# A change to a kernel

A Trainium2 kernel in raw Bass. Each change is traced through the code before it is run; then its result is given, and at the end why.

## The inputs

The reference program's inputs, by name, type and shape:

~~~text
L0_attn_x: float32 [16, 256, 128]
L0_attn_w_qkv: float32 [128, 384]
L0_attn_w_out: float32 [128, 128]
L0_attn_b_out: float32 [128]
L0_attn_proj: float32 [16, 8, 32]
L0_ffn_router_w: float32 [8, 128]
L0_ffn_router_b: float32 [8]
L0_ffn_temperature: float32 [1]
L0_ffn_wg: float32 [8, 128, 256]
L0_ffn_wp: float32 [8, 128, 256]
L0_ffn_wo: float32 [8, 256, 128]
~~~

## The kernel

This version passes the check below. Parts that the changes do not touch are left out, as marked.

~~~python
from contextlib import ExitStack
import concourse.bass as bass
from concourse import mybir
F32 = mybir.dt.float32
F32R = mybir.dt.float32r
I32 = mybir.dt.int32
ALU = mybir.AluOpType
ACT = mybir.ActivationFunctionType
AX_X = mybir.AxisListType.X
P = 128
LN_EPS = 1e-5
DEN_EPS = 1e-6
# ... lines 13 to 16 left out
def build_program(nc, x, wqT, wkT, wv, w_out, b_out, proj, router_wT, router_b, temperature, w_expert, out):
    D = wv.shape[0]
    NT = x.shape[1] // D
    NB = NT // 2
    HEADS, F = 16, proj.shape[1]
    HD = D // HEADS
    E = router_wT.shape[1]
# ... lines 24 to 26 left out
    CH = FEAT // P
    HC = HEADS // CH
    VC = HC * HD
    AUG = VC + HC
    TOPK = 2
    ST = 256
    SLOT_TILES = (NT * P * TOPK - E) // ST + E
    LOOP = 6
    GROUP = 4
    NG = NT // GROUP
    BY_ACT = 2
    LOOP_FROM = 2
    LINKS = 8
# ... lines 40 to 45 stand in the diff
    SPARE = SLOT_TILES * ST
    TOKENS = NT * P
    slots_x = nc.dram_tensor("slots_x", [SLOT_TILES * ST, DX], F32, kind="Internal").ap()
    rows_y = nc.dram_tensor("rows_y", [SLOT_TILES * ST + TOPK * TOKENS, D], F32, kind="Internal").ap()
    with ExitStack() as ctx:
        def sb(name, shape, dt=F32):
            return ctx.enter_context(nc.sbuf_tensor(name, shape, dt))
        def sem(name):
            return ctx.enter_context(nc.semaphore(name))
        ident = sb("ident", [P, P])
        ones = sb("ones", [P, P])
        earlier = sb("earlier", [P, P])
        head_of_row = sb("head_of_row", [P, HEADS])
        chunk_mask = sb("chunk_mask", [P, AUG])
        rank_of_expert = sb("rank_of_expert", [P, E])
        tile_number = sb("tile_number", [P, SLOT_TILES, E])
        scan_keep = sb("scan_keep", [P, E, NT])
        spare_row = sb("spare_row", [P, 2 * SLOT_TILES])
        eps_tile = sb("eps_tile", [P, 1])
        zeros = sb("zeros", [P, 2 * DX])
        acc = sb("acc", [P, NT, D])
        xn = sb("xn", [P, NT, DX])
        xnT = sb("xnT", [P, NT * P])
        wqT_sb, wkT_sb, wv_sb, w_out_sb = (sb(n, [P, D]) for n in ("wqT_sb", "wkT_sb", "wv_sb", "w_out_sb"))
        b_out_sb = sb("b_out_sb", [P, D])
# ... lines 71 to 78 left out
        stats = sb("stats", [P, NT, 6])
        moments = sb("moments", [P, NT, 2])
        std = sb("std", [P, NT])
        rstd = sb("rstd", [P, NT])
        shift = sb("shift", [P, NT])
# ... lines 84 to 94 left out
        W = NT * E
        scores = sb("scores", [P, W])
        row_max, row_sum, row_ln = (sb(n, [P, NT]) for n in ("row_max", "row_sum", "row_ln"))
# ... lines 98 to 101 left out
        gate_sum, gate_inv, best_rank = (sb(n, [P, NT]) for n in ("gate_sum", "gate_inv", "best_rank"))
        top = [sb(f"top{k}", [P, NT]) for k in range(TOPK)]
        chosen = [sb(f"chosen{k}", [P, W]) for k in range(TOPK)]
        is_best, ranked, mask = (sb(n, [P, W]) for n in ("is_best", "ranked", "mask"))
        top_sum, top_inv = sb("top_sum", [P, NT]), sb("top_inv", [P, NT])
        second_weight = sb("second_weight", [P, NT])
        totals, prefix, start = (sb(n, [P, E, NT]) for n in ("totals", "prefix", "start"))
        position, picked = sb("position", [P, W]), [sb(f"picked{k}", [P, W]) for k in range(TOPK)]
        padded_i, tiles_i = sb("padded_i", [P, E], I32), sb("tiles_i", [P, E], I32)
        tiles_f, tiles_end, first_slot = (sb(n, [P, E]) for n in ("tiles_f", "tiles_end", "first_slot"))
        slot_f = [sb(f"slot_f{k}", [P, NT]) for k in range(TOPK)]
        slot_i = [sb(f"slot_i{k}", [P, NT], I32) for k in range(TOPK)]
        past = sb("past", [P, SLOT_TILES, E])
        expert_f = sb("expert_f", [P, SLOT_TILES])
        expert_i = sb("expert_i", [P, SLOT_TILES], I32)
        w_tile = [sb(f"w_tile{i}", [P, 3 * FF]) for i in range(LOOP)]
        x_tile = [sb(f"x_tile{i}", [P, 2, USED]) for i in range(LOOP)]
        w_high = [sb(f"w_high{i}", [P, 2 * FF], F32R) for i in range(2)]
        w_low = [sb(f"w_low{i}", [P, 2 * FF], F32R) for i in range(2)]
        xT_high = [sb(f"xT_high{i}", [P, ST], F32R) for i in range(2)]
# ... lines 122 to 129 stand in the diff
        ND = CH * AUG
        x_landed = [sem(f"x_landed{g}") for g in range(NG)]
        feature_weights_landed, weights_landed, zeros_landed = (
            sem(n) for n in ("feature_weights_landed", "weights_landed", "zeros_landed"))
        zeros_set, consts_set, ident_set, chunk_mask_set = (
            sem(n) for n in ("zeros_set", "consts_set", "ident_set", "chunk_mask_set"))
        stats_done, moments_done, std_done, rstd_done, shift_done = (
            sem(n) for n in ("stats_done", "moments_done", "std_done", "rstd_done", "shift_done"))
        xn_by_dve, xn_by_act = sem("xn_by_dve"), sem("xn_by_act")
        xnT_ready, xnT_copied, scores_ready, base_added = (
            sem(n) for n in ("xnT_ready", "xnT_copied", "scores_ready", "base_added"))
        diag_ready, w_feat_ready, w_feat_copied = sem("diag_ready"), sem("w_feat_ready"), sem("w_feat_copied")
        xT_staged = [sem(f"xT_staged{i}") for i in range(2)]
        z_ready, z_negmax, z_shifted, feat_ready = (
            sem(n) for n in ("z_ready", "z_negmax", "z_shifted", "feat_ready"))
        v_ready, v_copied, kv_ready, kv_masked = (sem(n) for n in ("v_ready", "v_copied", "kv_ready", "kv_masked"))
        qT_ready, qT_copied, nd_ready, den_step, att_ready = (
            sem(n) for n in ("qT_ready", "qT_copied", "nd_ready", "den_step", "att_ready"))
        attT_ready, attT_copied, proj_ready, acc_added = (
            sem(n) for n in ("attT_ready", "attT_copied", "proj_ready", "acc_added"))
        route_step = sem("route_step")
        row_shifted, row_exped, row_summed, row_lned, row_normed = (
            sem(n) for n in ("row_shifted", "row_exped", "row_summed", "row_lned", "row_normed"))
        cols_in, col_maxed, col_summed, col_lned, col_normed, rows_in = (
            sem(n) for n in ("cols_in", "col_maxed", "col_summed", "col_lned", "col_normed", "rows_in"))
        gates_exped, mask_ready, counts_ready, slots_ready, experts_ready = (
            sem(n) for n in ("gates_exped", "mask_ready", "counts_ready", "slots_ready", "experts_ready"))
# ... lines 157 to 164 stand in the diff
            sem(n) for n in ("xT_ready", "up_ready", "relu_done", "hidden_ready", "y_ready", "y_copied"))
        planes_landed = [sem(f"planes_landed{i}") for i in range(PLANES)]
        planes_added, group_added = sem("planes_added"), sem("group_added")
        out_stored = sem("out_stored")
        N_FEATURE_WEIGHTS, N_WEIGHTS = 4, 5
        def routing_tile(j):
            return (j % 2) * NB + j // 2
        def by_tile(t):
            return t[:, :].rearrange("p (i e) -> p i e", e=E)
        def wide(t, n):
            return t[:, :].unsqueeze(2).broadcast_to([P, t.shape[1], n])
        def over_tiles(t, n):
            return t[:, :].unsqueeze(1).broadcast_to([P, n, t.shape[1]])
        def qT_bank(h, route):
            return QT_BANK if h == 0 or route else ROUTE_BANK
        def late(v, n):
            return not isinstance(v, int) or v >= n
        def attend_early(engine, step):
            step(-1, -1, 1, back=False, tail=False, route=True)
            step(0, 0, 0, tail=False, route=True)
            for b in range(1, LOOP_FROM):
                step(b, b // 2, b % 2)
            with engine.Fori(LOOP_FROM // 2, EARLY // 2) as i:
                step(2 * i, i, 0)
                step(2 * i + 1, i, 1)
        def attend_late(step):
            for b in range(EARLY, NB + 1):
# ... lines 192 to 197 stand in the diff
            return t[:, :].rearrange("p (two n) -> p two n", two=2)
        def exists(k):
            return not isinstance(k, int) or k < SLOT_TILES
        def experts(engine, step):
            for k in range(LOOP):
                step(k // LOOP, k % LOOP)
            last = (SLOT_TILES - LOOP + 1) // LOOP
            with engine.Fori(1, last) as q:
                for r in range(LOOP):
                    step(q, r)
            for k in range(LOOP * last, SLOT_TILES):
                step(k // LOOP, k % LOOP)
        block = ctx.enter_context(nc.Block())
        @block.sync
        def _(sp):
            for g in range(NG):
                cols = slice(g * GROUP * D, (g + 1) * GROUP * D)
                sp.dma_start(acc[:, g * GROUP:(g + 1) * GROUP, :].rearrange("p j d -> p (j d)"),
                             x[:, cols]).then_inc(x_landed[g], 16)
            for dst, src in ((wv_sb[:, :], wv), (w_out_sb[:, :], w_out), (b_out_sb[:, :], b_out.broadcast_to([P, D])),
                             (router_b_sb[:, :], router_b.broadcast_to([P, E])),
                             (temp_sb[:, :], temperature.broadcast_to([P, 1]))):
                sp.dma_start(dst, src).then_inc(weights_landed, 16)
            sp.wait_ge(zeros_set, 1)
            ZR = ST * SLOT_TILES // P
            for r in range(0, ZR, 2):
                rows = slots_x.rearrange("(p r) d -> p (r d)", p=P)
                sp.dma_start(rows[:, r * DX:(r + 2) * DX], zeros[:, :]).then_inc(zeros_landed, 16)
            def stage(f_half, par):
                f = 2 * f_half + par
                sp.wait_ge(z_ready, 4 * (f - 1))
                sp.wait_ge(v_ready, f - 1)
                cols = bass.ds(f * (2 * P), 2 * P)
                sp.dma_start(xT_stage[par][:, :], xnT[:, cols]).then_inc(xT_staged[par], 16)
            sp.wait_ge(xnT_copied, NG)
            with sp.Fori(LOOP_FROM // 2, EARLY // 2) as i:
                stage(i, 1)
                stage(i + 1, 0)
            expert_reg = sp.alloc_register("expert_reg")
# ... lines 237 to 243 stand in the diff
            def load_weights(k, q, r):
                sp.reg_load(expert_reg, expert_i[0:1, bass.ds(k, 1)])
                e = bass.ds(sp.snap(expert_reg, min_val=0, max_val=E - 1), 1)
                if late(k, LOOP):
                    sp.wait_ge(y_ready, k - LOOP + 1)
                sp.dma_start(w_tile[r][:, :], w_expert[e, :, :].rearrange("a p n -> (a p) n"))\
                    .then_inc(w_landed[r], 16)
            def expert_step(q, r):
                weights, rows = ahead(LOOP - 1, q, r), ahead(4, q, r)
                if exists(weights[0]) and late(weights[0], LOOP):
                    load_weights(*weights)
                if exists(rows[0]):
                    load_rows(*rows)
            sp.wait_ge(experts_ready, 1)
            for k in range(LOOP):
                load_weights(*ahead(k, 0, 0))
            for i in range(2):
                sp.wait_ge(scattered[i], 16 * NT * TOPK // 2)
# ... lines 262 to 269 stand in the diff
                    sp.wait_ge(group_added, g - PLANES + 1)
                cols = slice(g * GROUP * D, (g + 1) * GROUP * D)
                for k in range(TOPK):
                    sp.dma_start(y_plane[k][g % PLANES][:, :], planes[k, :, cols]).then_inc(planes_landed[g % PLANES], 16)
            def store_group(g):
                sp.wait_ge(group_added, g + 1)
                sp.wait_ge(acc_added, GROUP // 2 * (g + 1))
                cols = slice(g * GROUP * D, (g + 1) * GROUP * D)
                sp.dma_start(out[:, cols], acc[:, g * GROUP:(g + 1) * GROUP, :].rearrange("p j d -> p (j d)"))\
                    .then_inc(out_stored, 16)
            for g in range(PLANES):
                load_planes(g)
            for g in range(NG):
                if g + PLANES < NG:
                    load_planes(g + PLANES)
                store_group(g)
            sp.wait_ge(out_stored, 16 * NG)
        @block.gpsimd
        def _(pool):
            def row_after(k):
                pool.iota(xn[:, :, D], pattern=[[1, NT]], base=SPARE + k * TOKENS, channel_multiplier=NT,
                          allow_small_or_imprecise_dtypes=True).then_inc(meta_set, 1)
            pool.memset(zeros[:, :], 0.0).then_inc(zeros_set, 1)
            pool.memset(xn[:, :, D:DX], 0.0).then_inc(zeros_set, 1)
# ... lines 294 to 303 left out
                               pattern=[[-1, P]], channel_multiplier=1).then_inc(ident_set, 1)
            pool.affine_select(out=head_of_row[:, :], in_=head_of_row[:, :], compare_op=ALU.is_ge, fill=0.0, base=0,
                               pattern=[[-HD, HEADS]], channel_multiplier=1).then_inc(zeros_set, 1)
            pool.affine_select(out=earlier[:, :], in_=earlier[:, :], compare_op=ALU.is_ge, fill=0.0, base=-1,
                               pattern=[[1, P]], channel_multiplier=-1).then_inc(consts_set, 1)
            pool.wait_ge(zeros_set, 7)
            pool.affine_select(out=head_of_row[:, :], in_=head_of_row[:, :], compare_op=ALU.is_ge, fill=0.0,
                               base=HD - 1, pattern=[[HD, HEADS]], channel_multiplier=-1).then_inc(ident_set, 1)
            row_after(0)
            pool.iota(spare_row[:, :], pattern=[[P, 2 * SLOT_TILES]], base=0, channel_multiplier=1,
                      allow_small_or_imprecise_dtypes=True).then_inc(consts_set, 1)
            pool.memset(scan_keep[:, :, 0:1], 0.0).then_inc(consts_set, 1)
            pool.iota(rank_of_expert[:, :], pattern=[[-1, E]], base=E, channel_multiplier=0,
# ... lines 317 to 331 stand in the diff
                pool.wait_ge(slots_ready, k + 1)
                if k == 1:
                    for i in range(2):
                        pool.wait_ge(scattered[i], 16 * NT // 2)
                    row_after(1)
                    pool.tensor_copy(in_token_order(xn, D + 1), in_routing_order(second_weight)).then_inc(meta_set, 1)
                    pool.wait_ge(meta_set, 3)
                for j in range(NT):
                    i = routing_tile(j)
# ... lines 341 to 356 stand in the diff
                                   y_plane[1][g % PLANES][:, :], ALU.add).then_inc(planes_added, 1)
        CONSTS = 9
        @block.tensor
        def _(pe):
            def feature_weights():
                pe.wait_ge(diag_ready, 1)
                diag = proj_diag[:, :, :].rearrange("p h f -> p (h f)")
                pe.matmul(bank[2][:, :], wkT_sb[:, :], diag, start=True, stop=True).then_inc(w_feat_ready, 1)
                pe.matmul(bank[3][:, :], wqT_sb[:, :], diag, start=True, stop=True).then_inc(w_feat_ready, 1)
            def keep_warm(n, free_bank):
                for _ in range(n):
                    pe.matmul(bank[free_bank][:, 0:P], ones[:, :], ones[:, :], start=True, stop=True)
            def transposes(g):
                if g >= 2:
                    pe.wait_ge(xnT_copied, g - 1)
                pe.wait_ge(xn_by_dve, g + 1)
                pe.wait_ge(xn_by_act, g + 1)
                for t in range(GROUP):
                    mm = pe.transpose(bank[g % 2][:, t * P:(t + 1) * P], xn[:, g * GROUP + t, 0:D], ident[:, :])
                mm.then_inc(xnT_ready, 1)
            def router(g):
                pe.wait_ge(xnT_copied, g + 1)
                for t in range(GROUP):
                    j = g * GROUP + t
# ... lines 381 to 388 left out
            for g in range(NG):
# ... lines 390 to 399 left out
            def z(n, f, f_half, par):
                if n == 0 and not isinstance(f, int):
                    pe.wait_ge(xT_staged[par], 16 * (f_half + par - LOOP_FROM // 2))
                if late(f, 1):
                    pe.wait_ge(z_shifted, 4 * f + n - 3)
                pe.matmul(bank[Z_BANK + n][:, :], xT(f, par, n % 2), w_feat[:, n // 2, :],
                          start=True, stop=True).then_inc(z_ready, 1)
            def v(f, par):
                if late(f, 1):
# ... lines 409 to 413 left out
            def kv(b, par):
                pe.wait_ge(feat_ready, 4 * b + 2)
                pe.wait_ge(v_copied, b + 1)
                if late(b, 1):
                    pe.wait_ge(att_ready, b)
                if isinstance(b, int) and b == EARLY:
                    pe.wait_ge(y_copied, SLOT_TILES)
# ... lines 421 to 425 left out
            def qT(h, b, par, route):
# ... lines 427 to 432 left out
                elif late(b, 2):
# ... lines 434 to 461 left out
            def route_link(n):
                part = n % 5
                if n < 0:
                    router(NG - 1)
# ... lines 466 to 483 left out
            def step(b, b_half, par, front=True, back=True, tail=True, route=False):
                f, f_half, f_par = b + 1, b_half + par, 1 - par
                link = LINKS * f if route else None
                if front:
                    z(0, f, f_half, f_par)
                elif back:
                    keep_warm(6, ROUTE_BANK)
                if route:
                    route_link(link - 1)
                if front:
                    z(1, f, f_half, f_par)
                if route:
                    for n in range(3):
                        route_link(link + n)
                    z(2, f, f_half, f_par)
                    route_link(link + 3)
                    route_link(link + 4)
                    z(3, f, f_half, f_par)
                    route_link(link + 5)
                    route_link(link + 6)
                if front:
                    v(f, f_par)
                if back:
                    kv(b, par)
                if tail:
                    attention_T(b - 1)
                if not front and back:
                    keep_warm(3, ROUTE_BANK)
                if back:
                    qT(0, b, par, route)
                if front and not route:
                    z(2, f, f_half, f_par)
                if back:
                    qT(1, b, par, route)
                if route and back:
                    route_link(link + LINKS)
                if front and not route:
                    z(3, f, f_half, f_par)
                if tail:
                    project(b - 1, last=not back, route=route)
                if not front and back:
                    keep_warm(3, Z_BANK)
                if back:
                    numden(b, par)
            pe.wait_ge(xnT_copied, NG)
            pe.wait_ge(w_feat_copied, 2)
            attend_early(pe, step)
            def rows_T(k, q, r):
                pe.wait_ge(rows_landed[r], 16 * (q + 1))
                if late(k, 2):
                    pe.wait_ge(xT_low_ready, k - 1)
                for t in range(2):
                    mm = pe.transpose(bank[r % 2][:, t * P:(t + 1) * P], x_tile[r][:, t, 0:D], ident[:, :])
                mm.then_inc(xT_ready, 1)
            def up(k, q, r):
# ... lines 539 to 541 left out
                if late(k, 2):
# ... lines 543 to 551 left out
            def down(k, q, r):
                pe.wait_ge(hidden_ready, k + 1)
                if late(k, 2):
                    pe.wait_ge(y_copied, k - 1)
                for t in range(2):
                    for c in range(FC):
                        at = 2 * FF + c * D
                        mm = pe.matmul(bank[6 + r % 2][:, t * D:(t + 1) * D], hidden[r % 2][:, c, t * P:(t + 1) * P],
                                       w_tile[r][:, at:at + D], start=(c == 0), stop=(c == FC - 1))
                mm.then_inc(y_ready, 1)
            def expert_step(q, r):
                if exists(ahead(2, q, r)[0]):
                    rows_T(*ahead(2, q, r))
                if exists(ahead(1, q, r)[0]):
                    up(*ahead(1, q, r))
                down(*ahead(0, q, r))
            pe.wait_ge(v_copied, EARLY + 1)
            pe.wait_ge(z_shifted, 4 * (EARLY + 1))
            pe.wait_ge(acc_added, EARLY - 1)
            pe.wait_ge(att_ready, EARLY)
# ... lines 572 to 574 left out
            experts(pe, expert_step)
            attend_late(step)
        @block.scalar
        def _(act):
# ... lines 579 to 583 left out
            def root(g):
                act.wait_ge(moments_done, g + 1)
                tiles = slice(g * GROUP, (g + 1) * GROUP)
                act.activation(std[:, tiles], moments[:, tiles, 1], ACT.Sqrt, bias=eps_tile[:, :])\
                    .then_inc(std_done, 1)
            def normalise(g):
                act.wait_ge(shift_done, g + 1)
                for j in range((g + 1) * GROUP - BY_ACT, (g + 1) * GROUP):
                    ins = act.activation(xn[:, j, 0:D], acc[:, j, :], ACT.Identity, bias=shift[:, j:j + 1],
                                         scale=rstd[:, j:j + 1])
                ins.then_inc(xn_by_act, 1)
            def copy_xnT(g):
                act.wait_ge(xnT_ready, g + 1)
                act.copy(xnT[:, g * GROUP * P:(g + 1) * GROUP * P], bank[g % 2][:, :]).then_inc(xnT_copied, 1)
            for g in range(NG + 2):
                if g < NG:
                    root(g)
                if 1 <= g <= NG:
# ... lines 602 to 609 left out
            def features(n, f, par):
                act.wait_ge(z_shifted, 4 * f + n + 1)
                if late(f, 2):
# ... lines 613 to 617 left out
            def copy_v(f, par):
                act.wait_ge(v_ready, f + 1)
                if late(f, 2):
# ... lines 621 to 623 left out
            def copy_qT(h, b, route):
                act.wait_ge(qT_ready, 2 * b + h + 1)
                if late(b, 1):
                    act.wait_ge(nd_ready, b)
                act.copy(qT_sb[h][:, :], bank[qT_bank(h, route)][:, :]).then_inc(qT_copied, 1)
            def copy_attT(b):
                act.wait_ge(attT_ready, b + 1)
                if late(b, 1):
# ... lines 632 to 651 left out
            def step(b, b_half, par, front=True, back=True, tail=True, route=False):
                f, f_par = b + 1, 1 - par
                link = LINKS * f if route else None
                def links(*slots):
                    for n in slots:
                        if route:
                            route_link(link + n)
                links(0)
                if front:
                    features(0, f, f_par)
                links(1, 2)
                if front:
                    features(1, f, f_par)
                links(3, 4)
                if route:
                    features(2, f, f_par)
                    links(5, 6, 7)
                if back:
                    copy_qT(0, b, route)
                if tail:
                    copy_attT(b - 1)
                if route:
                    copy_v(f, f_par)
                if back:
                    copy_qT(1, b, route)
                if front and not route:
                    copy_v(f, f_par)
                    features(2, f, f_par)
                if front:
                    features(3, f, f_par)
            attend_early(act, step)
            def rows_high(k, q, r):
                act.wait_ge(xT_ready, k + 1)
                if late(k, 2):
# ... lines 686 to 690 left out
            def relu(k, q, r):
                act.wait_ge(up_ready, 2 * k + 1)
                if late(k, 2):
                    act.wait_ge(hidden_ready, k - 1)
                act.activation(gate_act[r % 2][:, :], bank[2 + r % 2][:, :], ACT.Relu).then_inc(relu_done, 1)
            def expert_step(q, r):
                if exists(ahead(2, q, r)[0]):
                    rows_high(*ahead(2, q, r))
                    weights_high(*ahead(2, q, r))
                if exists(ahead(1, q, r)[0]):
                    relu(*ahead(1, q, r))
# ... lines 702 to 706 left out
            experts(act, expert_step)
            attend_late(step)
        @block.vector
        def _(dve):
# ... lines 711 to 716 left out
            def statistics(g):
                dve.wait_ge(x_landed[g], 16)
                for t in range(GROUP):
                    ins = dve.bn_stats(stats[:, g * GROUP + t, :], acc[:, g * GROUP + t, :])
                ins.then_inc(stats_done, 1)
                dve.wait_ge(stats_done, g + 1)
                for t in range(GROUP):
                    ins = dve.bn_aggr(moments[:, g * GROUP + t, :], stats[:, g * GROUP + t, :])
                ins.then_inc(moments_done, 1)
            def normalise(g):
                tiles = slice(g * GROUP, (g + 1) * GROUP)
                dve.wait_ge(std_done, g + 1)
                dve.reciprocal(rstd[:, tiles], std[:, tiles]).then_inc(rstd_done, 1)
                dve.wait_ge(rstd_done, g + 1)
                dve.scalar_tensor_tensor(shift[:, tiles], moments[:, tiles, 0], -1.0, rstd[:, tiles],
                                         ALU.mult, ALU.mult).then_inc(shift_done, 1)
                for t in range(GROUP - BY_ACT):
                    j = g * GROUP + t
                    ins = dve.tensor_scalar(xn[:, j, 0:D], acc[:, j, :], moments[:, j, 0:1], rstd[:, j:j + 1],
                                            ALU.subtract, ALU.mult)
                ins.then_inc(xn_by_dve, 1)
            for g in range(NG + 1):
                if g < NG:
# ... lines 740 to 742 left out
                if g == 1:
                    dve.wait_ge(feature_weights_landed, 16 * N_FEATURE_WEIGHTS)
                    dve.wait_ge(ident_set, 2)
                    dve.tensor_tensor(proj_diag[:, :, :], over_tiles(proj_sb, HEADS), wide(head_of_row, F), ALU.mult)\
# ... lines 747 to 752 left out
            def z_shift(n, f):
                dve.wait_ge(z_negmax, 4 * f + n + 1)
                if late(f, 1):
                    dve.wait_ge(feat_ready, 4 * f + n - 3)
                dve.tensor_tensor(z_sb[n][:, :].rearrange("p (h f) -> p h f", f=F), args(n), wide(neg_max[n], F),
                                  ALU.add).then_inc(z_shifted, 1)
            def mask_kv(b, par):
                dve.wait_ge(kv_ready, b + 1)
                if late(b, 2):
                    dve.wait_ge(nd_ready, b - 1)
                dve.tensor_tensor(kv_sb[par][:, :, :], bank[KV_BANK][:, 0:CH * AUG].rearrange("p (c a) -> p c a", c=CH),
                                  over_tiles(chunk_mask, CH), ALU.mult).then_inc(kv_masked, 1)
            nd = bank[KV_BANK][:, ND:ND + 2 * CH * AUG].rearrange("p (c a) -> p c a", a=AUG)
            def denominators(b):
                dve.wait_ge(nd_ready, b + 1)
                dve.tensor_scalar(den[:, :, :], nd[:, :, VC:AUG], DEN_EPS, None, ALU.add).then_inc(den_step, 1)
            def invert(b):
                dve.wait_ge(den_step, 2 * b + 1)
                dve.reciprocal(inv_den[:, :, :], den[:, :, :]).then_inc(den_step, 1)
            def divide(b):
                dve.wait_ge(den_step, 2 * b + 2)
                if late(b, 1):
                    dve.wait_ge(attT_ready, b)
                dve.tensor_tensor(att[:, :].rearrange("p (c m d) -> p c m d", c=2 * CH, m=HC),
                                  nd[:, :, 0:VC].rearrange("p c (m d) -> p c m d", m=HC),
                                  inv_den[:, :, :].unsqueeze(3).broadcast_to([P, 2 * CH, HC, HD]), ALU.mult)\
# ... lines 779 to 786 stand in the diff
            def combine(g):
                dve.wait_ge(planes_added, g + 1)
                tiles = acc[:, g * GROUP:(g + 1) * GROUP, :].rearrange("p j d -> p (j d)")
                dve.tensor_tensor(tiles, y_plane[0][g % PLANES][:, :], tiles, ALU.add).then_inc(group_added, 1)
            own = [0]
            def settle(ins):
                own[0] += 1
                ins.then_inc(route_step, 1)
                dve.wait_ge(route_step, own[0])
            def choose(k, values):
                settle(dve.tensor_reduce(top[k][:, :], by_tile(values), AX_X, ALU.max))
                settle(dve.tensor_tensor(by_tile(is_best), by_tile(values), wide(top[k], E), ALU.is_equal))
                settle(dve.tensor_tensor(by_tile(ranked), by_tile(is_best), over_tiles(rank_of_expert, NT), ALU.mult))
                settle(dve.tensor_reduce(best_rank[:, :], by_tile(ranked), AX_X, ALU.max))
                settle(dve.tensor_tensor(by_tile(chosen[k]), by_tile(ranked), wide(best_rank, E), ALU.is_equal))
            def route_link(n):
                it, part = n // 5, n % 5
                if n < 5 * SINKHORN_ITERS:
                    if part == 0:
                        if it == 0:
                            dve.wait_ge(scores_ready, NG)
                            settle(dve.tensor_tensor(
                                by_tile(scores), bank[ROUTE_BANK][:, 0:W].rearrange("p (i e) -> p i e", e=E),
                                over_tiles(router_b_sb, NT), ALU.add))
# ... lines 811 to 819 left out
                    elif part == 1:
                        dve.wait_ge(row_exped, it + 1)
                        dve.tensor_reduce(row_sum[:, :], by_tile(row_exp), AX_X, ALU.add).then_inc(row_summed, 1)
# ... lines 823 to 830 left out
                    elif part == 4:
                        dve.wait_ge(col_lned, it + 1)
                        dve.tensor_scalar(col_log[:, :], bank[ROUTE_BANK][:, 0:W], col_negmax[:, :], col_ln[:, :],
                                          ALU.add, ALU.subtract).then_inc(col_normed, 1)
                elif n == 5 * SINKHORN_ITERS:
                    dve.wait_ge(gates_exped, 1)
                    settle(dve.tensor_reduce(gate_sum[:, :], by_tile(gate_exp), AX_X, ALU.add))
                    settle(dve.tensor_scalar(gate_sum[:, :], gate_sum[:, :], GATE_EPS, None, ALU.add))
# ... lines 839 to 841 left out
                elif n == 5 * SINKHORN_ITERS + 1:
                    settle(dve.scalar_tensor_tensor(rest[:, :], chosen[0][:, :], -4.0, gates[:, :], ALU.mult, ALU.add))
                    choose(1, rest)
                    dve.tensor_tensor(mask[:, :], chosen[0][:, :], chosen[1][:, :], ALU.add).then_inc(mask_ready, 1)
# ... lines 846 to 848 left out
            def share():
                settle(dve.tensor_tensor(top_sum[:, :], top[0][:, :], top[1][:, :], ALU.add))
                settle(dve.tensor_scalar(top_sum[:, :], top_sum[:, :], GATE_EPS, None, ALU.add))
                settle(dve.reciprocal(top_inv[:, :], top_sum[:, :]))
                dve.wait_ge(meta_set, 1)
                dve.tensor_tensor(in_token_order(xn, D + 1), in_routing_order(top[0]), in_routing_order(top_inv), ALU.mult)\
                    .then_inc(weights_set, 1)
                dve.tensor_tensor(second_weight[:, :], top[1][:, :], top_inv[:, :], ALU.mult).then_inc(weights_set, 1)
            def place():
# ... lines 858 to 860 left out
                settle(dve.tensor_tensor_scan(prefix[:, :, :].rearrange("p e i -> p (e i)"),
                                              scan_keep[:, :, :].rearrange("p e i -> p (e i)"),
                                              totals[:, :, :].rearrange("p e i -> p (e i)"), 0.0, ALU.mult, ALU.add))
                settle(dve.tensor_scalar(padded_i[:, :], prefix[:, :, NT - 1], float(ST - 1), None, ALU.add))
                settle(dve.tensor_scalar(tiles_i[:, :], padded_i[:, :], ST.bit_length() - 1, None,
                                         ALU.logical_shift_right))
                settle(dve.tensor_copy(tiles_f[:, :], tiles_i[:, :]))
                settle(dve.tensor_tensor_scan(tiles_end[:, :], ones[:, 0:E], tiles_f[:, :], 0.0, ALU.mult, ALU.add))
                settle(dve.tensor_tensor(first_slot[:, :], tiles_end[:, :], tiles_f[:, :], ALU.subtract))
                settle(dve.tensor_scalar(first_slot[:, :], first_slot[:, :], float(ST), None, ALU.mult))
                settle(dve.tensor_tensor(start[:, :, :], prefix[:, :, :], totals[:, :, :], ALU.subtract))
                settle(dve.tensor_tensor(start[:, :, :], start[:, :, :], wide(first_slot, NT), ALU.add))
                settle(dve.tensor_tensor(by_tile(position), bank[ROUTE_BANK][:, 0:W].rearrange("p (i e) -> p i e", e=E),
                                         start[:, :, :].rearrange("p e i -> p i e"), ALU.add))
                for k in range(TOPK):
                    settle(dve.tensor_tensor(picked[k][:, :], chosen[k][:, :], position[:, :], ALU.mult))
                    settle(dve.tensor_reduce(slot_f[k][:, :], by_tile(picked[k]), AX_X, ALU.add))
                    dve.tensor_copy(slot_i[k][:, :], slot_f[k][:, :]).then_inc(slots_ready, 1)
# ... lines 879 to 885 stand in the diff
                if divides:
                    denominators(b - 1)
                    invert(b - 1)
                    divide(b - 1)
                if front:
                    z_max(0, f)
                if route:
                    route_link(link)
                if front and not route:
                    z_max(1, f)
                if front:
                    z_shift(0, f)
                if route:
                    route_link(link + 1)
                    z_max(1, f)
                    route_link(link + 2)
                if front:
                    z_shift(1, f)
                if route:
# ... lines 905 to 912 stand in the diff
                    route_link(link + 4)
                if front:
                    z_shift(2, f)
                if route:
                    route_link(link + 5)
                if front:
                    z_max(3, f)
                if route:
                    route_link(link + 6)
                    z_shift(3, f)
                    route_link(link + 7)
                if back and route:
                    mask_kv(b, par)
# ... lines 926 to 933 stand in the diff
            dve.wait_ge(chunk_mask_set, 1 + 2 * HC)
            dve.wait_ge(consts_set, CONSTS)
            dve.wait_ge(weights_landed, 16 * N_WEIGHTS)
            settle(dve.tensor_scalar(temp_lim[:, :], temp_sb[:, :], 0.1, None, ALU.max))
            settle(dve.reciprocal(inv_temp[:, :], temp_lim[:, :]))
            attend_early(dve, step)
            denominators(EARLY - 1)
            invert(EARLY - 1)
            divide(EARLY - 1)
            def rows_low(k, q, r):
                dve.wait_ge(xT_high_ready, k + 1)
                dve.tensor_tensor(xT_low[r % 2][:, :], bank[r % 2][:, 0:ST], xT_high[r % 2][:, :].bitcast(F32),
                                  ALU.subtract).then_inc(xT_low_ready, 1)
            def multiply(k, q, r):
                dve.wait_ge(relu_done, k + 1)
                dve.wait_ge(up_ready, 2 * k + 2)
                if late(k, 2):
                    dve.wait_ge(y_ready, k - 1)
                dve.tensor_tensor(hidden[r % 2][:, :, :].rearrange("p c s -> p (c s)"), bank[4 + r % 2][:, :],
# ... lines 953 to 963 stand in the diff
                dve.wait_ge(w_high_ready, k + 1)
                if late(k, 2):
                    dve.wait_ge(up_ready, 2 * k - 2)
                dve.tensor_tensor(w_low[r % 2][:, :], w_tile[r][:, 0:2 * FF], w_high[r % 2][:, :].bitcast(F32),
                                  ALU.subtract).then_inc(w_low_ready, 1)
            def expert_step(q, r):
                if exists(ahead(2, q, r)[0]):
                    rows_low(*ahead(2, q, r))
                    weights_low(*ahead(2, q, r))
                if exists(ahead(1, q, r)[0]):
                    multiply(*ahead(1, q, r))
                copy_y(*ahead(0, q, r))
            for k in range(2):
# ... lines 977 to 987 stand in the diff
    import concourse.bacc as bacc
    from concourse.bass_utils import run_bass_kernel_spmd
    x = np.asarray(L0_attn_x)
    B, T, D = x.shape
    NT = B * T // P
    w_qkv = np.asarray(L0_attn_w_qkv)
    wg, wp, wo = (np.asarray(a) for a in (L0_ffn_wg, L0_ffn_wp, L0_ffn_wo))
    E, _, FF = wg.shape
    wo_rows = wo.reshape(E, FF // P, P, D).transpose(0, 2, 1, 3).reshape(E, P, FF // P * D)
    arrays = {
        "x_dram": x.reshape(NT, P, D).transpose(1, 0, 2).reshape(P, NT * D),
        "wqT_dram": w_qkv[:, 0:D].T,
        "wkT_dram": w_qkv[:, D:2 * D].T,
        "wv_dram": w_qkv[:, 2 * D:3 * D],
        "w_out_dram": np.asarray(L0_attn_w_out),
        "b_out_dram": np.asarray(L0_attn_b_out).reshape(1, D),
        "proj_dram": np.asarray(L0_attn_proj).reshape(D, -1),
# ... lines 1005 to 1012 left out
    out = nc.dram_tensor("out_dram", (P, NT * D), F32, kind="ExternalOutput").ap()
# ... lines 1014 to 1016 left out
    return got.reshape(P, NT, D).transpose(1, 0, 2).reshape(B, T, D)
~~~

## The check

Each version is built for the chip and then run in the instruction-level simulator with its race detector on. The run must end, and the outputs must be finite and agree with the reference within bounds. A version can fail by a data race, a semaphore race, a deadlock, NaN or inf, wrong values, a read of memory that it has not written, or a refusal by the build. The simulator fills memory that was never written with NaN and refuses most reads of bytes that still belong to an earlier tile.

## Change 1, to the kernel above

~~~diff
--- before.py
+++ after.py
@@ -40,6 +40,8 @@
     LAST_LINKS = 2
     EARLY = 12
     PER_BATCH = 6
+    LEAD = 6
+    YR = 16
     DX = D + 16
     USED = D + 2
     PLANES = 3
@@ -122,8 +124,8 @@
         xT_low = [sb(f"xT_low{i}", [P, ST], F32R) for i in range(2)]
         gate_act = [sb(f"gate_act{i}", [P, FC * ST]) for i in range(2)]
         hidden = [sb(f"hidden{i}", [P, FC, ST]) for i in range(2)]
-        y_tile = [sb(f"y_tile{i}", [P, 2, D]) for i in range(LOOP)]
-        row_i = [sb(f"row_i{i}", [P, 2], I32) for i in range(LOOP)]
+        row_f = sb("row_f", [P, SLOT_TILES, 2])
+        row_i = sb("row_i", [P, SLOT_TILES, 2], I32)
         y_plane = [[sb(f"y_plane{k}_{i}", [P, GROUP * D]) for i in range(PLANES)] for k in range(TOPK)]
         bank = [ctx.enter_context(nc.psum_tensor(f"bank{i}", [P, 512], F32)) for i in range(8)]
         V_BANK, Z_BANK, QT_BANK, KV_BANK, ROUTE_BANK = 0, 1, 5, 6, 7
@@ -157,8 +159,8 @@
         scattered = [sem(f"scattered{i}") for i in range(2)]
         w_landed = [sem(f"w_landed{i}") for i in range(LOOP)]
         rows_landed = [sem(f"rows_landed{i}") for i in range(LOOP)]
-        y_sent = [sem(f"y_sent{i}") for i in range(LOOP)]
-        meta_set, weights_set = sem("meta_set"), sem("weights_set")
+        y_sent = [sem(f"y_sent{i}") for i in range(YR)]
+        meta_set, weights_set, row_set = sem("meta_set"), sem("weights_set"), sem("row_set")
         w_high_ready, w_low_ready, xT_high_ready, xT_low_ready = (
             sem(n) for n in ("w_high_ready", "w_low_ready", "xT_high_ready", "xT_low_ready"))
         xT_ready, up_ready, relu_done, hidden_ready, y_ready, y_copied = (
@@ -192,6 +194,8 @@
                 step(b, b // 2, b % 2, front=b + 1 < NB, back=b < NB)
         def ahead(n, q, r):
             return LOOP * q + r + n, q + (r + n) // LOOP, (r + n) % LOOP
+        def y_tile(r, t):
+            return xn[:, 2 * (r % YR) + t, 0:D]
         def in_token_order(t, col):
             return t[:, :, col].rearrange("p (n two) -> p two n", two=2)
         def in_routing_order(t):
@@ -237,7 +241,7 @@
             xs = slots_x.rearrange("(k t p) d -> k p t d", t=2, p=P)
             def load_rows(k, q, r):
                 if late(k, LOOP):
-                    sp.wait_ge(y_sent[r], 2 * 16 * q)
+                    sp.wait_ge(y_copied, k - LOOP + 1)
                 sp.dma_start(x_tile[r][:, :, :],
                              xs[bass.ds(k, 1), :, :, 0:USED].rearrange("a p t d -> (a p) t d"))\
                     .then_inc(rows_landed[r], 16)
@@ -262,8 +266,8 @@
             for k in range(4):
                 load_rows(*ahead(k, 0, 0))
             experts(sp, expert_step)
-            for r in range(LOOP):
-                sp.wait_ge(y_sent[r], 2 * 16 * len(range(r, SLOT_TILES, LOOP)))
+            for r in range(YR):
+                sp.wait_ge(y_sent[r], 2 * 16 * len(range(r, SLOT_TILES, YR)))
             planes = rows_y[SPARE:SPARE + TOPK * TOKENS, :].rearrange("(k p j) d -> k p (j d)", k=TOPK, p=P)
             def load_planes(g):
                 if g >= PLANES:
@@ -317,15 +321,16 @@
                       allow_small_or_imprecise_dtypes=True).then_inc(consts_set, 1)
             pool.iota(tile_number[:, :, :], pattern=[[1, SLOT_TILES], [0, E]], base=0, channel_multiplier=0,
                       allow_small_or_imprecise_dtypes=True).then_inc(consts_set, 1)
+            def add_base(n):
+                j = n // 2
+                if n % 2 == 0:
+                    pool.tensor_tensor(acc[:, j, :], acc[:, j, :], xn[:, j, 0:D], ALU.add).then_inc(base_added, 1)
+                else:
+                    pool.wait_ge(base_added, n)
+                    pool.tensor_tensor(acc[:, j, :], acc[:, j, :], b_out_sb[:, :], ALU.add).then_inc(base_added, 1)
             pool.wait_ge(weights_landed, 16 * N_WEIGHTS)
-            for g in range(NG):
-                tiles = acc[:, g * GROUP:(g + 1) * GROUP, :]
-                pool.wait_ge(xn_by_dve, g + 1)
-                pool.wait_ge(xn_by_act, g + 1)
-                pool.tensor_tensor(tiles, tiles, xn[:, g * GROUP:(g + 1) * GROUP, 0:D], ALU.add)\
-                    .then_inc(base_added, 1)
-                pool.wait_ge(base_added, 2 * g + 1)
-                pool.tensor_tensor(tiles, tiles, over_tiles(b_out_sb, GROUP), ALU.add).then_inc(base_added, 1)
+            pool.wait_ge(xn_by_dve, NG)
+            pool.wait_ge(xn_by_act, NG)
             pool.wait_ge(zeros_landed, 16 * (ST * SLOT_TILES // P // 2))
             pool.wait_ge(weights_set, TOPK)
             for k in range(TOPK):
@@ -341,16 +346,19 @@
                     n = k * NT + j
                     if n >= 2:
                         pool.wait_ge(scattered[n % 2], 16 * (n // 2))
-                    pool.wait_ge(z_shifted, 4 * LOOP_FROM + 4 * n // PER_BATCH)
+                    pool.wait_ge(z_shifted, 4 * LOOP_FROM - LEAD + 4 * n // PER_BATCH)
                     pool.indirect_dma_start(slots_x, bass.IndirectOffsetOnAxis(slot_i[k][:, i:i + 1], 0),
                                             xn[:, j, :], None).then_inc(scattered[n % 2], 16)
+                    add_base(n)
             def send_rows(k, q, r):
                 pool.wait_ge(y_copied, k + 1)
                 for t in range(2):
-                    pool.indirect_dma_start(rows_y, bass.IndirectOffsetOnAxis(row_i[r][:, t:t + 1], 0),
-                                            y_tile[r][:, t, :], None).then_inc(y_sent[r], 16)
+                    pool.tensor_copy(row_i[:, k, t:t + 1], row_f[:, k, t:t + 1]).then_inc(row_set, 1)
+                    pool.wait_ge(row_set, 2 * k + t + 1)
+                    pool.indirect_dma_start(rows_y, bass.IndirectOffsetOnAxis(row_i[:, k, t:t + 1], 0), y_tile(r, t), None)\
+                        .then_inc(y_sent[r], 16)
             for k in range(SLOT_TILES):
-                send_rows(k, k // LOOP, k % LOOP)
+                send_rows(k, k // YR, k % YR)
             for g in range(NG):
                 pool.wait_ge(planes_landed[g % PLANES], 2 * 16 * (g // PLANES + 1))
                 pool.tensor_tensor(y_plane[0][g % PLANES][:, :], y_plane[0][g % PLANES][:, :],
@@ -779,8 +787,7 @@
                     .then_inc(att_ready, 1)
             def add_projection(b):
                 dve.wait_ge(proj_ready, b + 1)
-                if not late(b, 1):
-                    dve.wait_ge(base_added, 2 * NG)
+                dve.wait_ge(base_added, 4 * b + 4)
                 tiles = acc[:, bass.ds(2 * b, 2), :]
                 dve.tensor_tensor(tiles, bank[QT_BANK][:, 0:2 * P].rearrange("p (t d) -> p t d", t=2), tiles, ALU.add)\
                     .then_inc(acc_added, 1)
@@ -879,7 +886,7 @@
                 settle(dve.tensor_tensor(past[:, :, :], tile_number[:, :, :], over_tiles(tiles_end, SLOT_TILES), ALU.is_ge))
                 settle(dve.tensor_reduce(expert_f[:, :], past[:, :, :], AX_X, ALU.add))
                 dve.tensor_scalar(expert_i[:, :], expert_f[:, :], float(E - 1), None, ALU.min).then_inc(experts_ready, 1)
-            def step(b, b_half, par, front=True, back=True, tail=True, route=False, groups=()):
+            def step(b, b_half, par, front=True, back=True, tail=True, route=False):
                 f = b + 1
                 link = LINKS * f if route else None
                 divides = tail and not (isinstance(b, int) and b == EARLY)
@@ -905,8 +912,6 @@
                     route_link(link + 3)
                 if back and not route:
                     mask_kv(b, par)
-                for g in groups:
-                    combine(g)
                 if front:
                     z_max(2, f)
                 if route:
@@ -926,8 +931,6 @@
                     for n in range(LAST_LINKS):
                         route_link(link + LINKS + n)
                 if tail:
-                    if groups:
-                        dve.wait_ge(group_added, groups[-1] + 1)
                     add_projection(b - 1)
                 if front and not route:
                     z_shift(3, f)
@@ -953,11 +956,11 @@
                                   gate_act[r % 2][:, :], ALU.mult).then_inc(hidden_ready, 1)
             def copy_y(k, q, r):
                 dve.wait_ge(y_ready, k + 1)
-                if late(k, LOOP):
-                    dve.wait_ge(y_sent[r], 2 * 16 * q)
-                dve.tensor_tensor(row_i[r][:, :], x_tile[r][:, :, D], spare_row[:, bass.ds(2 * k, 2)], ALU.max)
+                if late(k, YR):
+                    dve.wait_ge(y_sent[k % YR], 2 * 16 * (k // YR))
+                dve.tensor_tensor(row_f[:, k, :], x_tile[r][:, :, D], spare_row[:, 2 * k:2 * k + 2], ALU.max)
                 for t in range(2):
-                    ins = dve.tensor_scalar(y_tile[r][:, t, :], bank[6 + r % 2][:, t * D:(t + 1) * D],
+                    ins = dve.tensor_scalar(y_tile(k, t), bank[6 + r % 2][:, t * D:(t + 1) * D],
                                             x_tile[r][:, t, D + 1:D + 2], None, ALU.mult)
                 ins.then_inc(y_copied, 1)
             def weights_low(k, q, r):
@@ -977,11 +980,14 @@
                 rows_low(k, 0, k)
                 weights_low(k, 0, k)
             multiply(0, 0, 0)
-            experts(dve, expert_step)
+            dve.wait_ge(base_added, 2 * NT)
+            for k in range(SLOT_TILES):
+                expert_step(k // LOOP, k % LOOP)
             def late_step(b, b_half, par, front, back):
-                groups = {EARLY + 2: (0, 1, 2), EARLY + 3: (3, 4, 5), EARLY + 4: (6, 7)}
-                step(b, b_half, par, front=front, back=back, groups=groups.get(b, ()))
+                step(b, b_half, par, front=front, back=back)
             attend_late(late_step)
+            for g in range(NG):
+                combine(g)
 def kernel(L0_attn_x, L0_attn_w_qkv, L0_attn_w_out, L0_attn_b_out, L0_attn_proj, L0_ffn_router_w, L0_ffn_router_b,
            L0_ffn_temperature, L0_ffn_wg, L0_ffn_wp, L0_ffn_wo):
     import numpy as np
~~~

### Trace

1. The hunks in order.
 - Constants: `LEAD = 6` and `YR = 16`.
 - Buffers: six `y_tile` and six `row_i` tensors go; `row_f` (F32) and `row_i` (I32), both `[P, SLOT_TILES, 2]`, come.
 - Semaphores: `y_sent` grows from 6 to 16, and `row_set` is new.
 - `y_tile(r, t)` is now a view `xn[:, 2 * (r % YR) + t, 0:D]`.
 - SP: `load_rows` waits on `y_copied`; the tail waits on 16 `y_sent`.
 - Pool: the group adds become `add_base(n)`, one per scatter; the `z_shifted` threshold drops by 6; `send_rows` gains a cast into `row_i`.
 - DVE: `add_projection` waits `base_added` at `4 * b + 4`; `groups` and its `group_added` wait go; `copy_y` uses `row_f` and the new view; expert steps are unrolled after `base_added >= 2 * NT`; `combine` runs last.

2. Sizes. The old groups 0 to 7 imply NG = 8, so NT = 32 and NB = 16. D = 128 from `proj_diag` and bank use. The view's largest index is 2 * 15 + 1 = 31, inside NT. SBUF loses 6 * 2 * 128 * 4 = 6144 bytes per partition and gains 16 * SLOT_TILES, under 1 KiB for the printed formula with a modest E, so space shrinks. Eleven semaphores are added; the printed list stays far below the 256 the Trainium skill gives.

3. `add_base`. For n = 0: `acc[:, 0, :] += xn[:, 0, 0:D]`, count 1. For n = 1: wait 1, add `b_out_sb`, count 2. For n = 32: j = 16. For n = 63: wait 63, j = 31, count 64. Every tile gets both adds once. The operands are SBUF only, legal for Pool. `b_out_sb` is covered by `weights_landed`. Do the in-place writes hit acc while ACT or DVE still normalise from it? `pool.wait_ge(xn_by_dve, NG)` and the `xn_by_act` twin come first, and each follows all its engine's reads.

4. `add_projection(b)` handles tiles 2b and 2b+1, made by n = 4b to 4b+3, so a count of 4b + 4 is exact. Could an even op 4b+4 fill in for an odd op 4b+3? Both are on Pool's queue, which the Trainium skill calls strict FIFO, and each odd op waits for the count before it. Both first-trip and loop forms use an affine b, as `proj_ready` does. A wait of 4b+4 for b = 10 is 44.

5. Can DVE wait for Pool while Pool waits for DVE? Pool's threshold is 8 - 6 + 4n // 6. In step b, before `add_projection(b - 1)`, DVE has issued z_shift 0, 1, 2 of f = b + 1, so z_shifted reaches 4(b+1) + 3.
 - b = 1: n to 3, threshold 4, available 11.
 - b = 9: n to 35, threshold 25, available 43.
 - b = 11: n to 43, threshold 30, available 51.
 - n = 63: threshold 44, and the early steps reach 52.
 The other gates include `slots_ready`, `weights_set` and the scatters' own completions. The call sites of `share` and `place` are left out; step 0 has `tail=False`, and `LAST_LINKS` sit in the routed step with `back`, before the first `add_projection`. The old code's wait for 2 * NG at b = 0 did not need scatters, so this is a new dependence, but what is printed makes no cycle.

6. Lowering the `z_shifted` threshold lets the scatters start earlier. Does their data depend on it? Offsets come under `slots_ready`, weights under `weights_set`, rows under `meta_set` (DVE waits for it before `weights_set`), zeroed slots under `zeros_landed`. None rests on z_shifted.

7. Reuse of xn for y. `copy_y(0)` writes `xn[:, 0:2, 0:D]`. Earlier readers:
 - Pool's adds: closed by `dve.wait_ge(base_added, 2 * NT)`.
 - Scatter DMAs reading `xn[:, j, :]`: SP waits `scattered[i]` at 16 * 32 for both before `load_rows`; then rows_landed, PE, y_ready, and DVE's wait in `copy_y`.
 - PE transposes: finished before `xnT_copied`, on which PE's attention depends.
 In the printed lines the late blocks do not read xn. The columns D and D+1 are not touched by the view.

8. Reuse within y. k = 16 writes the slot of k = 0 and waits `y_sent[0] >= 32`, both of its DMAs complete. k = 32 waits 64. Two DMAs share one semaphore, and the Trainium skill warns about intermediate counts; only full totals are waited for here, and no further DMA on that slot can start before the wait is met, since it needs y_copied for k = 16. SP's tail uses `len(range(r, SLOT_TILES, YR))`, which matches `send_rows(k, k // YR, k % YR)`. Tight.

9. Row indices. DVE writes `row_f[:, k, :]`, then two scales, the last raising `y_copied`; DVE is strict FIFO, and Pool waits k + 1. Pool casts to `row_i[:, k, t:t+1]`, raises `row_set`, waits 2k + t + 1, then issues the DMA: 1, 2 for k = 0 and 2k+1, 2k+2 later. Each k has its own columns, so nothing is overwritten. The values are integers below 2^24, exact in F32.

10. `load_rows(k)` overwrites `x_tile[r]` of k - 6. Its last reader is `copy_y(k - 6)`, whose increment brings y_copied to k - 5, equal to `k - LOOP + 1`. PE's transpose of that tile precedes y_ready and so y_copied. At SP's step k, `load_rows` for k + 4 needs y_copied k - 1, behind the steps already fed; no cycle.

11. The unrolled DVE experts: rows_low for k + 2, multiply for k + 1, copy_y for k, with the first two and `multiply(0, 0, 0)` done before. Parity r % 2 agrees since LOOP is even. The counts match PE's and ACT's for the same k. Pool needs nothing from DVE to reach base_added 64 beyond step 5.

12. The removed `group_added` wait protected `add_projection` after `combine` on acc. Now the order is reversed: `add_projection(15)` writes tiles 30 and 31, and `combine(7)` reads tiles 28 to 31 on the same engine. The Trainium skill says a same-engine read after write needs a semaphore. Is there one? `combine(7)` waits planes_added 8; Pool's add needs planes_landed; `load_planes(7)` waits `group_added` 7 - 3 + 1 = 5, raised by `combine(4)`, which follows `add_projection(15)` on DVE. So a later DVE instruction has completed first. `combine(6)` likewise depends on `combine(3)`. Groups 0 to 2 touch b = 0 to 5, finished before the experts because PE waits acc_added 11.

13. The end. SP issues load_planes(g + 3) after group_added g + 1, then stores on group_added and acc_added 2(g + 1), at most 16. Plane slots are reused only after `combine`. DVE reaches `combine(0)` without needing stores.

14. No fault survives. The riskiest new access is DVE's y write into xn, closed by `dve.wait_ge(base_added, 2 * NT)` and the scattered-to-y_ready chain; next is combine after add_projection, closed by load_planes' `group_added` wait. A pass is expected, with the left-out routing call sites as the residue.

Verdict before the run: it passes the check (chance of passing: 86 in 100).

### Result

The version passed the check. It also gave the right result on a Trainium2 chip.

## Why change 1 passed

A near version failed with a data race:

~~~text
RaceCondition: Single-core race (core 0)
WRITE(xn) without proper synchronization with prior op READ(xn) which is Pool instruction #152, but this WRITE is only synchronized with Pool instructions through #148.
Prior Instruction I-951 :  PL TensorTensor out=[dt.float32@acc_set+3968:[[4096, 128], [1, 128]]] in=[dt.float32@acc_set+3968:[[4096, 128], [1, 128]], dt.float32@xn_set+4464:[[4608, 128], [1, 128]]] op=AluOpType.add  update:S[base_added]++1
[cut]
~~~

From that version to this one:

~~~diff
--- before.py
+++ after.py
@@ -981,4 +981,5 @@
                 weights_low(k, 0, k)
             multiply(0, 0, 0)
+            dve.wait_ge(base_added, 2 * NT)
             for k in range(SLOT_TILES):
                 expert_step(k // LOOP, k % LOOP)
~~~

The easiest place to break is the reuse of `xn`. `y_tile` is now `xn[:, 2 * (r % YR) + t, 0:D]`, and Pool's `add_base` reads those same columns much later than the old group adds did.

The near version lacks only `dve.wait_ge(base_added, 2 * NT)`. Its message names a Pool add reading at `xn_set+4464`. With rows of 4608 elements over 32 tiles, that is 31 * 144, tile 31, and `acc_set+3968` is 31 * 128. So I-951 is the even add of `add_base(62)`. The write is not named; it is likely `copy_y(15)` with t = 1, the first to land in tile 31.

The scatter chain (`scattered`, then `load_rows`, PE, `y_ready`) reaches DVE but does not cover this add. The last scatter is issued after add 62 in program order without waiting for it, and the last `base_added` wait before that scatter is 61, which covers only add 60. That is likely #148.

The rule comes from the message: this write needs synchronisation with Pool instructions through the prior read, #152. In the passing version the count 64 needs `add_base(63)`, which waits for 63, the increment of add 62. DVE passes it before any `copy_y`.

The trace in hindsight. The forecast was right. Step 7 decided it: it separated Pool's adds from the scatter DMAs and closed the adds with `dve.wait_ge(base_added, 2 * NT)`, the very line missing in the near version. Recounted and holding: 64 adds in step 3, thresholds 4, 25, 30 and 44 against 11, 43, 51 and 52 in step 5, the `y_sent` totals 32 and 64 in step 8, and `group_added` 5 for `load_planes(7)` in step 12. Step 5 rested on left-out call sites of `share` and `place`, and step 7 partly on left-out readers of `xnT`. The pass settles the doubt about a cycle between Pool and DVE for this build.

To carry over. When a buffer is reused for new data while an engine's reads of it move later, check that the writer's waits cover those reads themselves, as their own increments do here: completion of DMAs issued on the same queue did not cover a compute read issued before the last of them.
